# A change to a kernel

A Trainium2 kernel in raw Bass. Each change is traced through the code before it is run; then its result is given, and at the end why.

## The kernel

This version passes the check below. Parts that the changes do not touch are left out, as marked.

~~~python
import math
from contextlib import ExitStack
import numpy as np
import concourse.bass as bass
from concourse import mybir
F32 = mybir.dt.float32
F32R = mybir.dt.float32r
U32 = mybir.dt.uint32
I32 = mybir.dt.int32
ALU = mybir.AluOpType
ACT = mybir.ActivationFunctionType
AX = mybir.AxisListType.X
P = 128
class Signal:
    def __init__(self, sem, step=1):
        self.sem, self.step, self.base = sem, step, 0
        self.inc = sem, step
    def __call__(self, n):
        return self.sem, self.base + n * self.step
    def ends(self, n):
        self.base += n * self.step
def build(nc, a, out):
    B, S, D = a["x"].shape
    T = B * S
    NT = T // P
    TB = S // P
    GW = 4 * P
    NG = T // GW
    PE, DVE, SCL, POOL, SP = nc.tensor, nc.vector, nc.scalar, nc.gpsimd, nc.sync
    with ExitStack() as ctx:
        def sb(name, shape, dt=F32, scope=ctx):
            return scope.enter_context(nc.sbuf_tensor(name, shape, dt))
        def signal(name, step=1):
            return Signal(ctx.enter_context(nc.semaphore(name)), step)
        banks = ctx.enter_context(nc.psum_tensor("banks", [P, 8, 512], F32))
        bank = [banks[:, n, :] for n in range(8)]
        x = sb("x", [P, NT, D])
        ROW = D + 12
        rows_x = sb("rows_x", [P, NT, ROW])
        xn = rows_x[:, :, 0:D]
        xnT = sb("xnT", [P, T])
        ident = sb("ident", [P, P])
        ident2 = sb("ident2", [P, 64])
        headmask = sb("headmask", [P, 16])
        blockones = sb("blockones", [P, P])
        iota_e = sb("iota_e", [P, 32])
# ... lines 47 to 54 stand in the diff
        mv = sb("mv", [P, NT, 2])
        rstd = sb("rstd", [P, NT])
        x_loaded = [signal(f"x_loaded{g}", 16) for g in range(NG)]
        small_loaded, route_loaded = signal("small_loaded", 16), signal("route_loaded", 16)
        pool_const, dve_const = signal("pool_const"), signal("dve_const")
# ... lines 60 to 62 left out
        def load_x(g):
            SP.dma_start(x[:, 4 * g:4 * g + 4, :], xr[:, 4 * g:4 * g + 4, :]).then_inc(*x_loaded[g].inc)
# ... lines 65 to 73 left out
        SCL.dma_start(temp[:, :], a["temp"].rearrange("(o a) -> o a", o=1).broadcast_to([P, 1])).then_inc(*route_loaded.inc)
# ... lines 75 to 80 left out
        bo1 = load_small("bo", [P, D], a["bo"].rearrange("(o d) -> o d", o=1).broadcast_to([P, D]))
        smalls = small_loaded(n_small[0])
        def constants():
            POOL.memset(ident[:, :], 0.0).then_inc(*pool_const.inc)
            POOL.memset(ident2[:, :], 0.0).then_inc(*pool_const.inc)
            POOL.memset(headmask[:, :], 1.0).then_inc(*pool_const.inc)
            POOL.iota(iota_e[:, :], pattern=[[1, 32]], base=0, channel_multiplier=0,
# ... lines 88 to 96 stand in the diff
            POOL.iota(rows_x[:, :, D + 4:D + 8], pattern=[[4 * P, NT], [1, 4]], base=0, channel_multiplier=4,
                      allow_small_or_imprecise_dtypes=True).then_inc(*pool_const.inc)
            POOL.wait_ge(*pool_const(10))
            POOL.affine_select(out=ident[:, :], in_=ident[:, :], compare_op=ALU.not_equal, fill=1.0,
                               base=0, pattern=[[-1, P]], channel_multiplier=1).then_inc(*pool_const.inc)
            for n, base in enumerate((0, -64)):
                POOL.affine_select(out=ident2[:, :], in_=ident2[:, :], compare_op=ALU.not_equal, fill=1.0,
                                   base=base, pattern=[[-1, 64]], channel_multiplier=1).then_inc(*pool_const.inc)
                POOL.wait_ge(*pool_const(12 + n))
            POOL.affine_select(out=headmask[:, :], in_=headmask[:, :], compare_op=ALU.is_ge, fill=0.0,
                               base=0, pattern=[[-8, 16]], channel_multiplier=1).then_inc(*pool_const.inc)
            POOL.wait_ge(*pool_const(14))
            POOL.affine_select(out=headmask[:, :], in_=headmask[:, :], compare_op=ALU.is_ge, fill=0.0,
                               base=7, pattern=[[8, 16]], channel_multiplier=-1).then_inc(*pool_const.inc)
            POOL.memset(mhalf[:, :], -0.5).then_inc(*pool_const.inc)
            POOL.affine_select(out=before[:, :], in_=ones[:, :], compare_op=ALU.is_ge, fill=0.0,
                               base=-1, pattern=[[1, P]], channel_multiplier=-1).then_inc(*pool_const.inc)
            POOL.wait_ge(*pool_const(17))
            for n in range(2):
                POOL.affine_select(out=upto[:, 32 * n:32 * n + 32], in_=ones[0:32, 0:32], compare_op=ALU.is_ge, fill=0.0,
                                   base=-n, pattern=[[1, 32]], channel_multiplier=-1).then_inc(*pool_const.inc)
                POOL.wait_ge(*pool_const(18 + n))
            DVE.memset(blockones[0:64, 0:64], 1.0).then_inc(*dve_const.inc)
            DVE.memset(blockones[0:64, 64:P], 0.0).then_inc(*dve_const.inc)
# ... lines 121 to 133 stand in the diff
            instruction.then_inc(*dve_chain.inc)
            links["dve"] += 1
            DVE.wait_ge(*dve_chain(links["dve"]))
# ... lines 137 to 143 left out
        def keep_warm(n, b):
            for _ in range(n):
                PE.matmul(b[:, 0:P], ident[:, :], ident[:, :], start=True, stop=True)
        var_ready, rstd_ready, xn_ready = signal("var_ready"), signal("rstd_ready"), signal("xn_ready")
        xT_transposed, xT_ready = signal("xT_transposed"), signal("xT_ready")
        class Norm:
# ... lines 150 to 179 left out
            def copy(self, g):
                SCL.wait_ge(*self.transposed(g))
                SCL.copy(xnT[:, g * GW:(g + 1) * GW], bank[6][:, :]).then_inc(*xT_ready.inc)
# ... lines 183 to 193 left out
        sg = [sb(f"sg{p}", [P, GW]) for p in range(2)]
        hT = [sb(f"hT{p}", [P, GW]) for p in range(2)]
# ... lines 196 to 200 left out
        gate_done, up_done, down_done = signal("gate_done"), signal("up_done"), signal("down_done")
# ... lines 202 to 210 left out
        class FFN0:
            E = 8
# ... lines 213 to 232 left out
            def route(n):
# ... lines 234 to 273 left out
                DV(DVE.tensor_reduce(out=total, in_=w, axis=AX, op=ALU.add))
                DV(DVE.tensor_scalar(total, total, 1e-8, 2.0, ALU.max, ALU.mult))
                DV(DVE.reciprocal(total, total))
# ... lines 277 to 285 stand in the diff
        zeroed = signal("zeroed", 16)
        def clear_sorted_rows():
            for c in range(NE * T // (16 * P)):
                SP.dma_start(sorted_rows[c * 16 * P:(c + 1) * 16 * P, :].rearrange("(p r) w -> p r w", r=16),
                             zeros[:, :].unsqueeze(1).broadcast_to([P, 16, ROW])).then_inc(*zeroed.inc)
        class Routed:
            loaded = signal("routed_loaded", 16)
            w, scratch = sb("routed_w", [P, NE, 3 * P]), sb("routed_scratch", [P, 64 * P])
        routed = Routed()
# ... lines 295 to 300 left out
                return piece if len(shape) == 1 else piece.rearrange("p (a b) -> p a b", b=shape[1])
            return part
        mask_ready, rank_mm, rows_ready, dispatched = signal("mask_ready"), signal("rank_mm"), signal("rows_ready"), signal("dispatched", 16)
# ... lines 304 to 319 stand in the diff
            PE.matmul(ps, expert.high[:, n, :], x_low[:, cols], start=False, stop=False)
            return PE.matmul(ps, expert.low[:, n, :], x_high[:, cols], start=False, stop=True)
        class Sorted:
            def __init__(self, name, scope, norm, splits, steps, ins, outs, another):
                def own_sb(n, shape, dt=F32):
                    return sb(f"{n}_{name}", shape, dt, scope)
                self.own_sb, self.scope, self.norm, self.another = own_sb, scope, norm, another
# ... lines 327 to 342 stand in the diff
                        exp=5, rank=5, weights=6, rows=6, low=7, count=7, tiles=8, table=9)
            SPREAD = dict(SOON, top=5, hot=6, counted=6, rank=6, weights=7, rows=7, low=9)
            def scalar_split(self, g):
                cols = slice(g * GW, (g + 1) * GW)
                SCL.wait_ge(*up_done(self.first // NG * (g + 1)))
                SCL.wait_ge(*self.norm.ready(g))
                SCL.copy(x_high[:, cols], xnT[:, cols]).then_inc(*x_high_ready.inc)
# ... lines 350 to 352 left out
            def pool_dispatch(self, g, power_after):
                POOL.wait_ge(*rows_ready(g + 1))
                for i in range(4 * TOPK):
                    if i == power_after and g < NG - 1:
                        self.norm.power(g + 1)
                    POOL.indirect_dma_start(sorted_rows, bass.IndirectOffsetOnAxis(self.row_of[:, g, i:i + 1], 0),
                                            rows_x[:, 4 * g + i // TOPK, :], None).then_inc(*dispatched.inc)
            def vector_group(self, g, updated):
# ... lines 361 to 386 left out
                so_far, chosen = self.so_far, self.chosen
# ... lines 388 to 411 left out
            def vector_low(self, g):
                cols = slice(g * GW, (g + 1) * GW)
                DVE.wait_ge(*x_high_ready(self.splits + g + 1))
                DVE.tensor_tensor(x_low[:, cols], xnT[:, cols], x_high[:, cols], ALU.subtract).then_inc(*sorted_low_ready.inc)
            def tensor_logits(self, g):
# ... lines 417 to 421 left out
                for t in range(4):
                    cols = slice((4 * g + t) * P, (4 * g + t + 1) * P)
# ... lines 424 to 426 left out
            def tensor_rank(self, g):
# ... lines 428 to 431 left out
                if g:
                    PE.wait_ge(*rows_ready(g))
                    PE.matmul(rank, ones[:, :], self.so_far[:, g, :].unsqueeze(1).broadcast_to([P, 4, NE]),
                              start=False, stop=False, skip_group_check=True)
                for t in range(3):
                    last = PE.matmul(rank[:, (t + 1) * NE:P], ones[:, :], mask[:, 4 * g + t, :].unsqueeze(1).broadcast_to([P, 3 - t, NE]),
# ... lines 438 to 479 stand in the diff
                PE.wait_ge(*rows_ready(NG))
                PE.matmul(bank[7][0:32, 0:1], self.so_far[:, NG, :], ones[:, 0:1], start=True, stop=True).then_inc(*count_mm.inc)
                yield
                PE.wait_ge(*tiles_ready(1))
                PE.matmul(bank[7][:, 0:64], self.spread32[:, 1, :], upto[:, :], start=True, stop=True)
# ... lines 485 to 493 stand in the diff
                if s > 1:
                    SCL.wait_ge(*hidden_done(s - 1))
                SCL.activation(sg[s % 2][:, :], bank[s % 2][:, :], ACT.Silu).then_inc(*silu_done.inc)
            def vector_shared(self, s):
                DVE.wait_ge(*silu_done(s + 1))
                DVE.wait_ge(*up_done(s + 1))
                if s > 1:
                    DVE.wait_ge(*down_done(s - 1))
                DVE.tensor_tensor(hT[s % 2][:, :], sg[s % 2][:, :], bank[2 + s % 2][:, :], ALU.mult).then_inc(*hidden_done.inc)
            def vector_shared_add(self, g):
                xg = x[:, 4 * g:4 * g + 4, :]
                DVE.wait_ge(*down_done(self.first + 4 * g + 4))
                DVE.scalar_tensor_tensor(out=xg, in0=bank[4 + g % 2][:, :].rearrange("p (j d) -> p j d", d=D), scalar=0.5,
                                         in1=xg, op0=ALU.mult, op1=ALU.add).then_inc(*shared_added.inc)
            def tensor_gate_up(self, s, experts, loads):
                g, e = divmod(s - self.first, SHARED)
                q, cols = s % 2, slice(g * GW, (g + 1) * GW)
# ... lines 511 to 516 left out
                product3(bank[q][:, :], experts[e], 0, cols).then_inc(*gate_done.inc)
                if s > 1:
                    PE.wait_ge(*hidden_done(s - 1))
                product3(bank[2 + q][:, :], experts[e], 1, cols).then_inc(*up_done.inc)
            def tensor_down(self, s, experts):
                g, e = divmod(s - self.first, SHARED)
                PE.wait_ge(*hidden_done(s + 1))
                if e == 0 and g > 1:
                    PE.wait_ge(*shared_added(g - 1))
                elif e == 0 and self.first:
                    PE.wait_ge(*scaled_done(self.first - 1 + g))
                for j in range(4):
                    last = PE.matmul(bank[4 + g % 2][:, j * P:(j + 1) * P], hT[s % 2][:, j * P:(j + 1) * P], experts[e].w[:, 2, :],
                                     start=e == j == 0, stop=e == j == SHARED - 1, skip_group_check=True)
                last.then_inc(*down_done.inc)
            def tiles(self):
                own_sb, table = self.own_sb, self.table
                tile = [own_sb(f"tile{p}", [P, 4, ROW]) for p in range(3)]
# ... lines 535 to 572 stand in the diff
                        if q > 2:
# ... lines 574 to 589 stand in the diff
                                     ).then_inc(*back_loaded[g].inc)
                def pool_engine():
# ... lines 592 to 598 stand in the diff
                                                    y[q % 6][:, i * P:(i + 1) * P], None).then_inc(*returned[q % 6].inc)
                def scalar_engine():
                    def silu_half(n):
# ... lines 602 to 653 stand in the diff
                        DVE.tensor_copy(t[0][:, half_cols[n]], bank[n][:, half_cols[n]]).then_inc(*t_ready.inc)
                    def evict_t(q):
                        DVE.wait_ge(*quad(tT_mm, q))
                        if q > 1:
                            DVE.wait_ge(*quad(pair_mm, q - 2))
                        DVE.tensor_copy(t[q % 2][:, :], bank[q % 2][:, :]).then_inc(*t_ready.inc)
                    def goals(q):
# ... lines 661 to 667 stand in the diff
                        if q > 2:
# ... lines 669 to 680 stand in the diff
                        else:
                            DVE.wait_ge(*left(rows_mm, q))
                        if q > 5:
                            DVE.wait_ge(*returned[q % 6](4 * (q // 6)))
                        n = those.stop - those.start
                        DVE.wait_ge(*goal_ready(q + 1))
                        DVE.tensor_tensor(y[q % 6][:, P * those.start:P * those.stop].rearrange("p (i d) -> p i d", d=P), rows_of_y(q, those),
                                          part[q % 3][:, those, 1].unsqueeze(2).broadcast_to([P, n, P]), ALU.mult).then_inc(*rows_out_ready.inc)
                    evict_t_half(0)
                    evict_t_half(1)
# ... lines 691 to 697 stand in the diff
                    weighted_y(0, halves[1])
                    DVE.wait_ge(*quad(silu_ready, 1))
                    hidden(1)
                    evict_t(2)
                    goals(2)
# ... lines 703 to 719 stand in the diff
                    PE.wait_ge(*table_ready(1))
                    PE.wait_ge(*routed.loaded(8))
                    def transposes(q, those=range(4)):
# ... lines 723 to 821 stand in the diff
                scalar_engine()
                vector_engine()
                tensor_engine()
                self.pair = [home[:, :].rearrange("p (t d) -> p t d", d=D) for home in sg + hT]
                self.back, self.back_here = back, [s(1) for s in back_loaded]
                last_but_two = QUADS - 3
                self.all_but_last = returned[last_but_two % 6](4 * (last_but_two // 6 + 1))
                self.paired, self.combined = ([s(g + 1) for g in range(NG)] for s in (pair_added, combined))
                for s in (mask_ready, rank_mm, rows_ready, shared_added, combined, sorted_low_ready, pair_added):
                    s.ends(NG)
# ... lines 832 to 848 stand in the diff
                POOL.wait_ge(*self.back_here[g])
                POOL.tensor_tensor(self.pair[g], self.back[g][:, :, 2, :], self.back[g][:, :, 3, :], ALU.add).then_inc(*pair_added.inc)
            def vector_sum(self, g):
                xg, b = x[:, 4 * g:4 * g + 4, :], self.back[g]
                DVE.wait_ge(*self.back_here[g])
                half = routed.scratch[:, 8 * P * g:8 * P * (g + 1)].rearrange("p (t n d) -> p t n d", n=2, d=D)
# ... lines 855 to 884 left out
        def ffn0(updated, outer, norm, srt=None, following=None):
# ... lines 886 to 892 left out
            rows, STEPS = FFN0.E, NG * FFN0.E
            steps = STEPS + (4 * SHARED if srt else 0)
# ... lines 895 to 931 left out
            def pool_engine():
                def low(g):
                    cols = slice(g * GW, (g + 1) * GW)
# ... lines 935 to 1015 left out
            def vector_engine():
                def split(g):
                    cols = slice(g * GW, (g + 1) * GW)
                    DVE.wait_ge(*norm.ready(g))
                    DVE.tensor_copy(x_high[:, cols], xnT[:, cols]).then_inc(*x_high_ready.inc)
                def hidden(s):
                    DVE.wait_ge(*silu_done(s + 1))
                    DVE.wait_ge(*up_done(s + 1))
                    if s > 1:
                        DVE.wait_ge(*down_done(s - 1))
                    DVE.tensor_tensor(hT[s % 2][:, :], sg[s % 2][:, :], bank[2 + s % 2][:, :], ALU.mult).then_inc(*hidden_done.inc)
# ... lines 1027 to 1992 left out
    rows = lambda w: w.reshape(4, P, w.shape[1])
# ... lines 1994 to 2015 left out
~~~

## The check

Each version is built for the chip and then run in the instruction-level simulator with its race detector on. The run must end, and the outputs must be finite and agree with the reference within bounds. A version can fail by a data race, a semaphore race, a deadlock, NaN or inf, wrong values, a read of memory that it has not written, or a refusal by the build. The simulator fills memory that was never written with NaN and refuses most reads of bytes that still belong to an earlier tile.

## Change 1, to the kernel above

~~~diff
--- before.py
+++ after.py
@@ -47,8 +47,8 @@
         mhalf = sb("mhalf", [P, NT])
         ones, before = sb("ones", [P, P]), sb("before", [P, P])
         upto = sb("upto", [32, 64])
-        steps64 = sb("steps64", [32, 32])
-        own2, row64, spare = sb("own2", [P, 2]), sb("row64", [P, 1]), sb("spare", [P, P])
+        steps128 = sb("steps128", [32, 16])
+        own, spare = sb("own", [P, 1]), sb("spare", [P, P])
         zeros = sb("zeros", [P, ROW])
         off_center, primed = sb("off_center", [P, 1]), sb("primed", [P, 1])
         stats = sb("stats", [P, NT, 6])
@@ -88,9 +88,9 @@
                       allow_small_or_imprecise_dtypes=True).then_inc(*pool_const.inc)
             POOL.memset(ones[:, :], 1.0).then_inc(*pool_const.inc)
             POOL.memset(zeros[:, :], 0.0).then_inc(*pool_const.inc)
-            POOL.iota(steps64[:, :], pattern=[[64, 32]], base=0, channel_multiplier=0,
+            POOL.iota(steps128[:, :], pattern=[[P, 16]], base=0, channel_multiplier=0,
                       allow_small_or_imprecise_dtypes=True).then_inc(*pool_const.inc)
-            POOL.iota(own2[:, :], pattern=[[1, 2]], base=0, channel_multiplier=2,
+            POOL.iota(own[:, :], pattern=[[0, 1]], base=0, channel_multiplier=1,
                       allow_small_or_imprecise_dtypes=True).then_inc(*pool_const.inc)
             POOL.iota(spare[:, :], pattern=[[P, P]], base=4 * T, channel_multiplier=1,
                       allow_small_or_imprecise_dtypes=True).then_inc(*pool_const.inc)
@@ -121,13 +121,9 @@
             DVE.memset(blockones[64:P, 0:64], 0.0).then_inc(*dve_const.inc)
             DVE.memset(blockones[64:P, 64:P], 1.0).then_inc(*dve_const.inc)
             DVE.memset(off_center[:, :], 0.5 - CENTER).then_inc(*dve_const.inc)
-            DVE.wait_ge(*pool_const(8))
-            DVE.tensor_scalar(row64[:, :], own2[:, 0:1], 0.5, None, ALU.mult).then_inc(*dve_const.inc)
-            DVE.wait_ge(*dve_const(6))
-            DVE.tensor_scalar(row64[64:P, :], row64[64:P, :], -64.0, None, ALU.add).then_inc(*dve_const.inc)
             for engine in (PE, SCL, DVE, POOL, SP):
                 engine.wait_ge(*pool_const(19))
-                engine.wait_ge(*dve_const(7))
+                engine.wait_ge(*dve_const(5))
         dve_chain, pool_chain = signal("dve_chain"), signal("pool_chain")
         links = {"dve": 0, "pool": 0}
         def DV(instruction):
@@ -277,9 +273,8 @@
                 DVE.tensor_tensor(wtab[:, ids, 0:8], w, all8(total), ALU.mult).then_inc(*wtab_ready.inc)
                 yield "weights"
         NE, TOPK, SHARED = 32, 4, 4
-        ROWS = P // 2
-        PAIRS_OF_TILES = (T * TOPK // ROWS + NE) // 2
-        QUADS = PAIRS_OF_TILES // 4
+        TILES = T * TOPK // P + NE - 1
+        QUADS = (TILES + 3) // 4
         SLOT, GOAL_WEIGHT, WEIGHT = slice(D, D + TOPK), slice(D + TOPK, ROW), slice(D + 2 * TOPK, ROW)
         sorted_rows = nc.dram_tensor("sorted_rows", (NE * T, ROW), F32, kind="Internal").ap()
         expert_rows = nc.dram_tensor("expert_rows", (TOPK * T + 4 * QUADS * P, D), F32, kind="Internal").ap()
@@ -304,16 +299,15 @@
         count_mm, tiles_ready, upto_mm, spread_ready, spread_mm, table_ready = (
             signal(n) for n in ("count_mm", "tiles_ready", "upto_mm", "spread_ready", "spread_mm", "table_ready"))
         tile_loaded, returned = ([signal(f"{n}{p}", 16) for p in range(m)] for n, m in (("tile_loaded", 3), ("returned", 6)))
-        tT_mm, t_ready, goal_ready, odd_ready = (signal(n) for n in ("tT_mm", "t_ready", "goal_ready", "odd_ready"))
-        pair_mm, silu_ready, hr_ready, hrT_mm, hrT_ready = (signal(n) for n in ("pair_mm", "silu_ready", "hr_ready", "hrT_mm", "hrT_ready"))
+        tT_mm, t_ready, goal_ready, w_here = (signal(n) for n in ("tT_mm", "t_ready", "goal_ready", "w_here"))
+        pair_mm, silu_ready, h_ready = (signal(n) for n in ("pair_mm", "silu_ready", "h_ready"))
         rows_mm, rows_out_ready = signal("rows_mm"), signal("rows_out_ready")
         back_loaded = [signal(f"back_loaded{g}", 16) for g in range(NG)]
         head_loaded = signal("head_loaded", 16)
         pair_added = signal("pair_added")
         shared_added, combined = signal("shared_added"), signal("combined")
-        pe_register = [PE.alloc_register(f"pe_expert{n}") for n in range(8)]
         act_register = [SCL.alloc_register(f"act_expert{n}") for n in range(8)]
-        sp_register = [SP.alloc_register(f"sp_row{n}") for n in range(16)]
+        sp_register = [SP.alloc_register(f"sp_row{n}") for n in range(8)]
         hot, product, mask = (r[n] for n in "bcd")
         def product3(ps, expert, n, cols):
             PE.matmul(ps, expert.high[:, n, :], x_high[:, cols], start=True, stop=False)
@@ -327,16 +321,14 @@
                 self.splits, self.first, self.steps, self.ins, self.outs = splits, steps, steps + 4 * SHARED, ins, outs
                 self.so_far = own_sb("so_far", [P, NG + 1, NE])
                 self.place, self.row_of = own_sb("place", [P, 4 * TOPK]), own_sb("row_of", [P, NG, 4 * TOPK], U32)
-                self.column, self.tiles_of = own_sb("column", [32, 2]), own_sb("tiles_of", [32, 32])
+                self.column, self.tiles_of = own_sb("column", [32, 2]), own_sb("tiles_of", [32, 16])
                 self.spread32 = product[0:32, :, :].rearrange("p t e -> p (t e)")[:, 0:2 * P].rearrange("p (c j) -> p c j", j=P)
-                self.diagonal = hot[:, :, :].rearrange("p t e -> p (t e)")[:, 0:6 * PAIRS_OF_TILES].rearrange(
-                    "p (h c j) -> p h c j", h=2, c=3)
-                self.chosen = own_sb("chosen", [P, NE])
-                self.within, self.opened = own_sb("within", [P, 2, NE]), own_sb("opened", [P, 2, NE])
-                self.found, self.facts = own_sb("found", [P, 2, 3, NE]), own_sb("facts", [P, 2, 4])
+                self.diagonal = hot[:, :, :].rearrange("p t e -> p (t e)")[:, 0:3 * P].rearrange("p (c j) -> p c j", j=P)
+                self.chosen, self.opened = own_sb("chosen", [P, NE]), own_sb("opened", [P, NE])
+                self.found, self.facts = own_sb("found", [P, 3, NE]), own_sb("facts", [P, 4])
                 self.power, self.whole = own_sb("power", [P, 4, TOPK]), own_sb("whole", [P, 4, TOPK])
-                self.table = own_sb("table", [1, 2, 2, PAIRS_OF_TILES], I32)
-                self.expert_at, self.spare_at, self.valid = (own_sb(n, [P, PAIRS_OF_TILES]) for n in ("expert_at", "spare_at", "valid"))
+                self.table = own_sb("table", [1, 2, P], I32)
+                self.expert_at, self.spare_at, self.valid = (own_sb(n, [P, P]) for n in ("expert_at", "spare_at", "valid"))
             VECTOR = ("variance", "normalised", "scores", "top", "hot", "counted", "weights", "rows")
             TABLES = ("count", "tiles", "table")
             SOON = dict(variance=0, normalised=1, transposes=2, copy=3, logits=3, split=4, scores=4, top=4, hot=5, counted=5,
@@ -438,42 +430,36 @@
                                      start=False, stop=t == 2, skip_group_check=True)
                 last.then_inc(*rank_mm.inc)
             def vector_tables(self):
-                column, tiles_of, spread32, within, opened = self.column, self.tiles_of, self.spread32, self.within, self.opened
+                column, tiles_of, spread32, chosen, opened = self.column, self.tiles_of, self.spread32, self.chosen, self.opened
                 found, facts, diagonal, valid = self.found, self.facts, self.diagonal, self.valid
                 DVE.wait_ge(*count_mm(1))
                 DV(DVE.tensor_copy(column[:, 0:1], bank[7][0:32, 0:1]))
-                DV(DVE.tensor_scalar(tiles_of[:, :], steps64[:, :], column[:, 0:1], None, ALU.is_lt))
+                DV(DVE.tensor_scalar(tiles_of[:, :], steps128[:, :], column[:, 0:1], None, ALU.is_lt))
                 DV(DVE.tensor_reduce(out=column[:, 1:2], in_=tiles_of[:, :], axis=AX, op=ALU.add))
                 DVE.tensor_scalar(spread32[:, 0, :], ones[0:32, :], column[:, 0:1], None, ALU.mult)
                 DVE.tensor_scalar(spread32[:, 1, :], ones[0:32, :], column[:, 1:2], None, ALU.mult).then_inc(*tiles_ready.inc)
                 yield
                 DVE.wait_ge(*upto_mm(1))
-                for h in range(2):
-                    DVE.tensor_scalar(within[:, h, :], bank[7][:, 0:32], own2[:, h:h + 1], None, ALU.is_le)
-                    last = DVE.tensor_scalar(opened[:, h, :], bank[7][:, 32:64], own2[:, h:h + 1], None, ALU.is_le)
-                DV(last)
-                DV(DVE.tensor_tensor(within[:, :, :], opened[:, :, :], within[:, :, :], ALU.subtract))
-                DVE.tensor_tensor(found[:, :, 0, :], iota_e[:, :].unsqueeze(1).broadcast_to([P, 2, NE]), within[:, :, :], ALU.mult)
-                for h in range(2):
-                    last = DVE.tensor_tensor(found[:, h, 1:3, :], bank[7][:, 32:96].rearrange("p (c e) -> p c e", e=NE),
-                                             within[:, h, :].unsqueeze(1).broadcast_to([P, 2, NE]), ALU.mult)
-                DV(last)
-                DV(DVE.tensor_reduce(out=facts[:, :, 0:3], in_=found[:, :, :, :], axis=AX, op=ALU.add))
-                DV(DVE.tensor_tensor(facts[:, :, 3], own2[:, :], facts[:, :, 1], ALU.subtract))
-                DV(DVE.tensor_scalar(facts[:, :, 3], facts[:, :, 3], float(ROWS), None, ALU.mult))
-                DVE.scalar_tensor_tensor(out=facts[:, :, 1], in0=facts[:, :, 0], scalar=float(T), in1=facts[:, :, 3], op0=ALU.mult, op1=ALU.add)
-                DV(DVE.tensor_tensor(facts[:, :, 2], facts[:, :, 2], facts[:, :, 3], ALU.subtract))
-                for h in range(2):
-                    for n in range(3):
-                        last = DVE.tensor_scalar(diagonal[:, h, n, :], ident[:, 0:PAIRS_OF_TILES], facts[:, h, n:n + 1], None, ALU.mult)
+                DVE.tensor_scalar(chosen[:, :], bank[7][:, 0:32], own[:, 0:1], None, ALU.is_le)
+                DV(DVE.tensor_scalar(opened[:, :], bank[7][:, 32:64], own[:, 0:1], None, ALU.is_le))
+                DV(DVE.tensor_tensor(chosen[:, :], opened[:, :], chosen[:, :], ALU.subtract))
+                DVE.tensor_tensor(found[:, 0, :], iota_e[:, :], chosen[:, :], ALU.mult)
+                DV(DVE.tensor_tensor(found[:, 1:3, :], bank[7][:, 32:96].rearrange("p (c e) -> p c e", e=NE),
+                                     chosen[:, :].unsqueeze(1).broadcast_to([P, 2, NE]), ALU.mult))
+                DV(DVE.tensor_reduce(out=facts[:, 0:3], in_=found[:, :, :], axis=AX, op=ALU.add))
+                DV(DVE.tensor_scalar(facts[:, 3:4], own[:, :], facts[:, 1:2], float(P), ALU.subtract, ALU.mult))
+                DVE.scalar_tensor_tensor(out=facts[:, 1:2], in0=facts[:, 0:1], scalar=float(T), in1=facts[:, 3:4], op0=ALU.mult, op1=ALU.add)
+                DV(DVE.tensor_tensor(facts[:, 2:3], facts[:, 2:3], facts[:, 3:4], ALU.subtract))
+                for n in range(3):
+                    last = DVE.tensor_scalar(diagonal[:, n, :], ident[:, :], facts[:, n:n + 1], None, ALU.mult)
                 last.then_inc(*spread_ready.inc)
                 yield
                 DVE.wait_ge(*spread_mm(1))
-                spread = bank[7][:, 0:6 * PAIRS_OF_TILES].rearrange("p (h c j) -> p h c j", h=2, c=3)
-                DVE.tensor_copy(self.table[0:1, :, :, :], spread[0:1, :, 0:2, :].rearrange("o h c j -> o c h j"))
-                DV(DVE.tensor_scalar(valid[:, :], spread[:, 0, 2, :], row64[:, 0:1], None, ALU.is_gt))
-                DVE.scalar_tensor_tensor(out=self.expert_at[:, :], in0=spread[:, 0, 0, :], scalar=1.0, in1=valid[:, :], op0=ALU.add, op1=ALU.mult)
-                DVE.scalar_tensor_tensor(out=self.spare_at[:, :], in0=spread[:, 0, 2, :], scalar=row64[:, 0:1], in1=spare[:, 0:PAIRS_OF_TILES],
+                spread = bank[7][:, 0:3 * P].rearrange("p (c j) -> p c j", j=P)
+                DVE.tensor_copy(self.table[0:1, :, :], spread[0:1, 0:2, :])
+                DV(DVE.tensor_scalar(valid[:, :], spread[:, 2, :], own[:, 0:1], None, ALU.is_gt))
+                DVE.scalar_tensor_tensor(out=self.expert_at[:, :], in0=spread[:, 0, :], scalar=1.0, in1=valid[:, :], op0=ALU.add, op1=ALU.mult)
+                DVE.scalar_tensor_tensor(out=self.spare_at[:, :], in0=spread[:, 2, :], scalar=own[:, 0:1], in1=spare[:, :],
                                          op0=ALU.is_le, op1=ALU.mult).then_inc(*table_ready.inc)
                 yield
             def tensor_tables(self):
@@ -485,9 +471,8 @@
                 PE.matmul(bank[7][:, 64:96], self.spread32[:, 0, :], ident[0:32, 0:32], start=True, stop=True).then_inc(*upto_mm.inc)
                 yield
                 PE.wait_ge(*spread_ready(1))
-                of_tile = self.diagonal[:, :, :, :].rearrange("p h c j -> p h (c j)")
-                PE.matmul(bank[7][0:64, 0:6 * PAIRS_OF_TILES], ones[:, 0:64], of_tile[:, :, :].rearrange("p h c -> p (h c)"), start=True, stop=True)
-                PE.matmul(bank[7][64:P, 0:3 * PAIRS_OF_TILES], ones[:, 0:64], of_tile[:, 1, :], start=True, stop=True).then_inc(*spread_mm.inc)
+                PE.matmul(bank[7][:, 0:3 * P], ones[:, :], self.diagonal[:, :, :].rearrange("p c j -> p (c j)"),
+                          start=True, stop=True).then_inc(*spread_mm.inc)
                 yield
             def scalar_shared(self, s):
                 SCL.wait_ge(*gate_done(s + 1))
@@ -535,38 +520,34 @@
                 goal = own_sb("goal", [P, 4 * QUADS], U32)
                 match, both = own_sb("match", [P, 4, TOPK]), own_sb("both", [P, 4, 2, TOPK])
                 part = [own_sb(f"part{p}", [P, 4, 2]) for p in range(3)]
-                odd = [routed.scratch[:, p * 12 * P:(p + 1) * 12 * P].rearrange("p (i c) -> p i c", i=4) for p in range(3)]
+                here = [routed.scratch[:, p * 12 * P:(p + 1) * 12 * P].rearrange("p (i c) -> p i c", i=4) for p in range(3)]
                 t = [own_sb(f"t{p}", [P, GW]) for p in range(2)]
-                h = [own_sb(f"h{p}", [P, GW]) for p in range(2)]
                 y = [own_sb(f"y{p}", [P, GW]) for p in range(6)]
                 back = [home.rearrange("p (t n d) -> p t n d", n=TOPK, d=D)
                         for home in (xnT[:, :], r_home[:, :, :, :].rearrange("p a t e -> p (a t e)"), x_high[:, :].bitcast(F32), x_low[:, :].bitcast(F32))]
-                def pairs(q):
-                    b = 2 + 2 * (q % 2)
-                    return banks[:, b:b + 2, :].rearrange("p b (i c) -> p (b i) c", c=2 * P)
-                halves = [slice(0, 2), slice(2, 4)]
+                def tiles_of_quad(q):
+                    return min(4, TILES - 4 * q)
+                def gate(q, cols=slice(0, GW)):
+                    return bank[4 if q % 2 or q == 0 and cols.start >= 2 * P else 2][:, cols]
+                def up(q, cols=slice(0, GW)):
+                    return bank[5 if q % 2 or q == 0 and cols.start >= 2 * P else 3][:, cols]
                 half_cols = [slice(0, 2 * P), slice(2 * P, GW)]
                 def quad(signal_of_quad, q):
                     return signal_of_quad(q + 2)
                 def left(signal_of_quad, q, half=1):
                     return signal_of_quad(2 * q + half + 1 if q < 2 else q + 3)
                 def loaded(q):
-                    return tile_loaded[q % 3](8 * (q // 3) + (8 if q % 3 else 4))
+                    return tile_loaded[q % 3](4 * (q // 3) + (4 if q % 3 else 2))
                 def bank_of_rows(q, i):
                     return bank[i // 2 if q == 0 else q % 2][:, i * P:(i + 1) * P]
-                def bank_of_hT(q, i):
-                    return bank[4 if q == 0 and i > 1 else 6][:, i * P:(i + 1) * P]
+                halves = [slice(0, 2), slice(2, 4)]
                 def bank_of_y(q, i):
-                    return bank[0 if q < 2 and i > 1 else 7][:, i * P:(i + 1) * P]
+                    return bank[6 + q % 2][:, i * P:(i + 1) * P]
                 def rows_of_y(q, those):
-                    return bank[0 if q < 2 and those.start else 7][:, P * those.start:P * those.stop].rearrange("p (i d) -> p i d", d=P)
-                LATER = 8
+                    return bank[6 + q % 2][:, P * those.start:P * those.stop].rearrange("p (i d) -> p i d", d=P)
                 def sync_engine():
-                    def load_rows(q):
-                        for h in range(2):
-                            SP.load(sp_register[8 * h:8 * h + 8], table[0:1, 1, h, 4 * q:4 * q + 8])
                     SP.wait_ge(*table_ready(1))
-                    load_rows(0)
+                    SP.load(sp_register, table[0:1, 1, 0:8])
                     SP.wait_ge(*down_done(self.steps))
                     SP.wait_ge(*dispatched(4 * TOPK * NG))
                     for q in range(QUADS):
@@ -574,16 +555,15 @@
                             SP.wait_ge(*quad(tT_mm, q - 3))
                             SP.wait_ge(*goal_ready(q - 2))
                         if q > 0 and q % 2 == 0:
-                            load_rows(q)
+                            SP.load(sp_register, table[0:1, 1, 4 * q:4 * q + 8])
                         for i in range(4):
-                            for h in range(2):
-                                row = SP.snap(sp_register[8 * h + 4 * (q % 2) + i], min_val=0, max_val=NE * T - ROWS)
-                                SP.dma_start(tile[q % 3][ROWS * h:ROWS * h + ROWS, i, :], sorted_rows[bass.ds(row, ROWS), :]).then_inc(
-                                    *(head_loaded if q == 0 and i > 1 else tile_loaded[q % 3]).inc)
+                            row = SP.snap(sp_register[4 * (q % 2) + i], min_val=0, max_val=NE * T - P)
+                            SP.dma_start(tile[q % 3][:, i, :], sorted_rows[bass.ds(row, P), :]).then_inc(
+                                *(head_loaded if q == 0 and i > 1 else tile_loaded[q % 3]).inc)
                         if q == 3 and self.another:
                             load_experts(kept, a["ffn1_w"][0:4, :, :, :], 0)
                     for p in range(6):
-                        SP.wait_ge(*returned[p](4 * len(range(p, QUADS, 6))))
+                        SP.wait_ge(*returned[p](sum(tiles_of_quad(q) for q in range(p, QUADS, 6))))
                     for g in range(NG):
                         SP.dma_start(back[g].rearrange("p t n d -> p t (n d)"),
                                      expert_rows[g * TOPK * GW:(g + 1) * TOPK * GW, :].rearrange("(t p n) d -> p t (n d)", p=P, n=TOPK)
@@ -592,7 +572,7 @@
                     for q in range(QUADS):
                         POOL.wait_ge(*goal_ready(q + 1))
                         POOL.wait_ge(*left(rows_out_ready, q, 0 if q < 2 else 1))
-                        for i in range(4):
+                        for i in range(tiles_of_quad(q)):
                             if q < 2 and i == 2:
                                 POOL.wait_ge(*left(rows_out_ready, q))
                             POOL.indirect_dma_start(expert_rows, bass.IndirectOffsetOnAxis(goal[:, 4 * q + i:4 * q + i + 1], 0),
@@ -602,52 +582,37 @@
                         SCL.wait_ge(*pair_mm(n + 1))
                         if n == 0:
                             SCL.wait_ge(*hidden_done(self.steps))
-                        SCL.activation(sg[0][:, half_cols[n]].rearrange("p (i n) -> p i n", n=P), pairs(0)[:, halves[n], 0:P],
-                                       ACT.Silu).then_inc(*silu_ready.inc)
-                    def evict_hT_half(n):
-                        SCL.wait_ge(*hrT_mm(n + 1))
-                        if n == 0:
-                            SCL.wait_ge(*down_done(self.steps))
-                        SCL.copy(hT[0][:, half_cols[n]], bank[(6, 4)[n]][:, half_cols[n]]).then_inc(*hrT_ready.inc)
+                        SCL.activation(sg[0][:, half_cols[n]], gate(0, half_cols[n]), ACT.Silu).then_inc(*silu_ready.inc)
                     expert = {}
                     def experts_of(q):
-                        SCL.load(act_register, table[0:1, 0, 1, 4 * q:4 * q + 8])
+                        SCL.load(act_register, table[0:1, 0, 4 * q:4 * q + 8])
                         for i in range(8):
                             expert[4 * q + i] = SCL.snap(act_register[i], min_val=0, max_val=NE - 1)
-                    def odd_weights(q):
+                    def weights(q):
                         if q % 2 == 0:
                             experts_of(q)
                         if q > 2:
                             SCL.wait_ge(*left(rows_mm, q - 3))
                         for i in range(4):
-                            last = SCL.copy(odd[q % 3][:, i, :], routed.w[:, bass.ds(expert[4 * q + i], 1), :].rearrange("p o c -> p (o c)"))
-                        last.then_inc(*odd_ready.inc)
+                            last = SCL.copy(here[q % 3][:, i, :], routed.w[:, bass.ds(expert[4 * q + i], 1), :].rearrange("p o c -> p (o c)"))
+                        last.then_inc(*w_here.inc)
                     def silu(q):
                         SCL.wait_ge(*quad(pair_mm, q))
                         if q > 1:
-                            SCL.wait_ge(*quad(hr_ready, q - 2))
-                        SCL.activation(sg[q % 2][:, :].rearrange("p (i n) -> p i n", n=P), pairs(q)[:, :, 0:P], ACT.Silu).then_inc(*silu_ready.inc)
-                    def evict_hT(q):
-                        SCL.wait_ge(*quad(hrT_mm, q))
-                        if q > 1:
-                            SCL.wait_ge(*left(rows_mm, q - 2))
-                        SCL.copy(hT[q % 2][:, :], bank[6][:, :]).then_inc(*hrT_ready.inc)
+                            SCL.wait_ge(*quad(h_ready, q - 2))
+                        SCL.activation(sg[q % 2][:, :], gate(q), ACT.Silu).then_inc(*silu_ready.inc)
                     SCL.wait_ge(*table_ready(1))
                     SCL.wait_ge(*routed.loaded(8))
-                    odd_weights(0)
-                    odd_weights(1)
+                    weights(0)
+                    weights(1)
                     silu_half(0)
                     silu_half(1)
-                    evict_hT_half(0)
-                    evict_hT_half(1)
-                    odd_weights(2)
+                    weights(2)
                     silu(1)
-                    evict_hT(1)
                     for n in range(2, QUADS):
                         if n + 1 < QUADS:
-                            odd_weights(n + 1)
+                            weights(n + 1)
                         silu(n)
-                        evict_hT(n)
                 def vector_engine():
                     def evict_t_half(n):
                         DVE.wait_ge(*tT_mm(n + 1))
@@ -661,7 +626,7 @@
                         rows, js = tile[q % 3], slice(4 * q, 4 * q + 4)
                         DVE.wait_ge(*loaded(q))
                         if q == 0:
-                            DVE.wait_ge(*head_loaded(4))
+                            DVE.wait_ge(*head_loaded(2))
                         DV(DVE.tensor_tensor(match[:, :, :], rows[:, :, SLOT], self.expert_at[:, js].unsqueeze(2).broadcast_to([P, 4, TOPK]), ALU.is_equal))
                         DV(DVE.tensor_tensor(both[:, :, :, :], rows[:, :, GOAL_WEIGHT].rearrange("p i (c n) -> p i c n", n=TOPK),
                                              match[:, :, :].unsqueeze(2).broadcast_to([P, 4, 2, TOPK]), ALU.mult))
@@ -669,12 +634,10 @@
                             DVE.wait_ge(*left(rows_out_ready, q - 3))
                         DV(DVE.tensor_reduce(out=part[q % 3][:, :, :], in_=both[:, :, :, :], axis=AX, op=ALU.add))
                         DVE.tensor_tensor(goal[:, js], part[q % 3][:, :, 0], self.spare_at[:, js], ALU.add).then_inc(*goal_ready.inc)
-                    def hidden(q, those=slice(0, 4)):
+                    def hidden(q, cols=slice(0, GW)):
                         if q > 1:
-                            DVE.wait_ge(*quad(hrT_mm, q - 2))
-                        cols = slice(P * those.start, P * those.stop)
-                        DVE.tensor_tensor(h[q % 2][:, cols].rearrange("p (i n) -> p i n", n=P), sg[q % 2][:, cols].rearrange("p (i n) -> p i n", n=P),
-                                          pairs(q)[:, those, P:2 * P], ALU.mult).then_inc(*hr_ready.inc)
+                            DVE.wait_ge(*left(rows_mm, q - 2))
+                        DVE.tensor_tensor(hT[q % 2][:, cols], sg[q % 2][:, cols], up(q, cols), ALU.mult).then_inc(*h_ready.inc)
                     def weighted_y(q, those=slice(0, 4)):
                         if q < 2:
                             DVE.wait_ge(*left(rows_mm, q, those.start // 2))
@@ -691,7 +654,9 @@
                     goals(0)
                     for n in range(2):
                         DVE.wait_ge(*silu_ready(n + 1))
-                        hidden(0, halves[n])
+                        if n == 0:
+                            DVE.wait_ge(*down_done(self.steps))
+                        hidden(0, half_cols[n])
                     evict_t(1)
                     goals(1)
                     weighted_y(0, halves[0])
@@ -703,17 +668,13 @@
                     weighted_y(1, halves[0])
                     weighted_y(1, halves[1])
                     for n in range(2, QUADS):
-                        if n >= LATER and n + 1 < QUADS:
+                        if n + 1 < QUADS:
                             evict_t(n + 1)
-                        if n == 3:
-                            weighted_y(2)
                         DVE.wait_ge(*quad(silu_ready, n))
                         hidden(n)
-                        if n > 3:
+                        if n > 2:
                             weighted_y(n - 1)
                         if n + 1 < QUADS:
-                            if n < LATER:
-                                evict_t(n + 1)
                             goals(n + 1)
                     weighted_y(QUADS - 1)
                 def tensor_engine():
@@ -723,99 +684,58 @@
                         for i in those:
                             last = PE.transpose(bank_of_rows(q, i), tile[q % 3][:, i, 0:D], ident[:, :])
                         last.then_inc(*tT_mm.inc)
-                    expert = {}
-                    def experts_of(q):
-                        PE.load(pe_register, table[0:1, 0, 0, 4 * q:4 * q + 8])
-                        for i in range(8):
-                            expert[4 * q + i] = PE.snap(pe_register[i], min_val=0, max_val=NE - 1)
-                    def weights(q, i, h, cols):
-                        if h:
-                            return odd[q % 3][:, i, cols]
-                        return routed.w[:, bass.ds(expert[4 * q + i], 1), cols].rearrange("p o c -> p (o c)")
-                    def gate_up_rows(q, those=range(4), counts=True):
+                    def gate_up_rows(q, those=range(4)):
                         if those.start == 0:
-                            PE.wait_ge(*odd_ready(q + 1))
+                            PE.wait_ge(*w_here(q + 1))
                         for i in those:
-                            for h in range(2):
-                                rows = slice(i * P + ROWS * h, i * P + ROWS * h + ROWS)
-                                last = PE.matmul(pairs(q)[ROWS * h:ROWS * h + ROWS, i, :], t[q % 2][:, rows], weights(q, i, h, slice(0, 2 * P)),
+                            rows = slice(i * P, (i + 1) * P)
+                            for n, ps in enumerate((gate(q, rows), up(q, rows))):
+                                last = PE.matmul(ps, here[q % 3][:, i, n * P:(n + 1) * P], t[q % 2][:, rows],
                                                  start=True, stop=True)
-                        if counts:
-                            last.then_inc(*pair_mm.inc)
-                    def transposes_h(q, those=range(4)):
-                        for i in those:
-                            last = PE.transpose(bank_of_hT(q, i), h[q % 2][:, i * P:(i + 1) * P], ident[:, :])
-                        last.then_inc(*hrT_mm.inc)
+                        last.then_inc(*pair_mm.inc)
                     def down_rows(q, those=range(4)):
                         for i in those:
-                            for h in range(2):
-                                rows = slice(i * P + ROWS * h, i * P + ROWS * h + ROWS)
-                                last = PE.matmul(bank_of_y(q, i)[ROWS * h:ROWS * h + ROWS, :], hT[q % 2][:, rows], weights(q, i, h, slice(2 * P, 3 * P)),
-                                                 start=True, stop=True)
+                            last = PE.matmul(bank_of_y(q, i), hT[q % 2][:, i * P:(i + 1) * P], here[q % 3][:, i, 2 * P:3 * P], start=True, stop=True)
                         last.then_inc(*rows_mm.inc)
-                    experts_of(0)
                     keep_busy(2, bank[0])
                     PE.wait_ge(*dispatched(4 * TOPK * NG))
                     keep_busy(2, bank[0])
                     PE.wait_ge(*loaded(0))
                     transposes(0, range(2))
-                    PE.wait_ge(*head_loaded(4))
+                    PE.wait_ge(*head_loaded(2))
                     transposes(0, range(2, 4))
                     PE.wait_ge(*t_ready(1))
                     gate_up_rows(0, range(2))
                     PE.wait_ge(*t_ready(2))
+                    PE.wait_ge(*shared_added(NG))
                     gate_up_rows(0, range(2, 4))
-                    PE.wait_ge(*shared_added(NG))
-                    PE.wait_ge(*hr_ready(1))
-                    transposes_h(0, range(2))
                     PE.wait_ge(*loaded(1))
                     transposes(1)
-                    PE.wait_ge(*hr_ready(2))
-                    transposes_h(0, range(2, 4))
-                    PE.wait_ge(*hrT_ready(1))
+                    PE.wait_ge(*h_ready(1))
                     down_rows(0, range(2))
-                    PE.wait_ge(*hrT_ready(2))
+                    PE.wait_ge(*h_ready(2))
                     down_rows(0, range(2, 4))
                     PE.wait_ge(*quad(t_ready, 1))
-                    gate_up_rows(1, range(2), False)
-                    gate_up_rows(1, range(2, 4))
+                    gate_up_rows(1)
                     PE.wait_ge(*loaded(2))
-                    PE.wait_ge(*left(rows_out_ready, 0))
                     transposes(2)
-                    keep_warm(3, bank[1])
-                    PE.wait_ge(*quad(hr_ready, 1))
-                    transposes_h(1)
                     for n in range(2, QUADS):
-                        if n % 2 == 0:
-                            experts_of(n)
                         PE.wait_ge(*quad(t_ready, n))
-                        PE.wait_ge(*quad(hr_ready, n - 2))
-                        gate_up_rows(n, range(2), False)
-                        if n > 3:
-                            gate_up_rows(n, range(2, 4))
-                        if n < LATER:
-                            PE.wait_ge(*quad(hrT_ready, n - 1))
-                            PE.wait_ge(*left(rows_out_ready, n - 2))
-                            if n == 2:
-                                down_rows(1, range(2))
-                                down_rows(1, range(2, 4))
-                            else:
-                                down_rows(n - 1)
-                        if n < 4:
-                            gate_up_rows(n, range(2, 4))
+                        PE.wait_ge(*quad(h_ready, n - 2))
+                        gate_up_rows(n)
                         if n + 1 < QUADS:
                             PE.wait_ge(*loaded(n + 1))
-                            if n == 3:
-                                PE.wait_ge(*left(rows_out_ready, 1))
                             transposes(n + 1)
-                        if n >= LATER:
-                            PE.wait_ge(*quad(hrT_ready, n - 1))
-                            PE.wait_ge(*left(rows_out_ready, n - 2))
+                        PE.wait_ge(*quad(h_ready, n - 1))
+                        if n > 2:
+                            PE.wait_ge(*left(rows_out_ready, n - 3))
+                        if n == 2:
+                            down_rows(1, range(2))
+                            down_rows(1, range(2, 4))
+                        else:
                             down_rows(n - 1)
-                        PE.wait_ge(*quad(hr_ready, n))
-                        transposes_h(n)
-                    PE.wait_ge(*quad(hrT_ready, QUADS - 1))
-                    PE.wait_ge(*left(rows_out_ready, QUADS - 2))
+                    PE.wait_ge(*quad(h_ready, QUADS - 1))
+                    PE.wait_ge(*left(rows_out_ready, QUADS - 3))
                     down_rows(QUADS - 1)
                 sync_engine()
                 pool_engine()
@@ -832,17 +752,17 @@
                 for s in (count_mm, tiles_ready, upto_mm, spread_ready, spread_mm, table_ready):
                     s.ends(1)
                 dispatched.ends(4 * TOPK * NG)
-                for s in (goal_ready, odd_ready):
+                for s in (goal_ready, w_here):
                     s.ends(QUADS)
-                for s in (tT_mm, t_ready, pair_mm, silu_ready, hr_ready, hrT_mm, hrT_ready):
+                for s in (tT_mm, t_ready, pair_mm, silu_ready, h_ready):
                     s.ends(QUADS + 1)
                 for s in (rows_mm, rows_out_ready):
                     s.ends(QUADS + 2)
                 for p in range(3):
-                    tile_loaded[p].ends(8 * len(range(p, QUADS, 3)) - (0 if p else 4))
-                head_loaded.ends(4)
+                    tile_loaded[p].ends(4 * len(range(p, QUADS, 3)) - (0 if p else 2))
+                head_loaded.ends(2)
                 for p in range(6):
-                    returned[p].ends(4 * len(range(p, QUADS, 6)))
+                    returned[p].ends(sum(tiles_of_quad(q) for q in range(p, QUADS, 6)))
                 for s in back_loaded:
                     s.ends(1)
             def pool_pair(self, g):
~~~

### Trace

1. The hunks in order, without judgement.
 - Constants: `steps128` [32,16] and `own` [P,1] replace `steps64`, `own2` and `row64`. Two DVE ops and the `pool_const(8)` wait go, and `dve_const` goes from 7 to 5.
 - Sizes: `TILES = T*TOPK//P + NE - 1`, `QUADS = (TILES+3)//4`.
 - Signals: `w_here` and `h_ready` replace `odd_ready` and the `hr*` signals. The PE registers are dropped and SP keeps 8.
 - Tables: one tile per column, `diagonal` 3*P wide, `table` [1,2,P].
 - `tensor_tables`: one matmul into bank 7, columns 0:384.
 - `tiles`: `here` on `routed.scratch`, `h` dropped, `gate`/`up` on banks 2 to 5, y on banks 6 and 7.
 - SP: one 128-row DMA per tile. POOL: `tiles_of_quad` scatters. SCL: `weights` copies and silu. DVE: `hidden` writes hT. PE: new order without h transposes.
 - `ends` counts.

2. Sizes. `back` has four homes zipped with NG groups, and the old `steps64` covered 32*64 = 2048, so T = 2048, NT = 16 and NG = 4. TILES = 64+31 = 95 and QUADS = 24, against 20 before. The sum of ceil(c/128) over 32 experts that total 8192 rows is at most floor((8192+32*127)/128) = 95. The tile bound holds.

3. Constants. `pool_const` increments are replaced one for one, so `pool_const(10)` and 19 stand. DVE has four `blockones` memsets plus `off_center`, which makes 5 and matches `dve_const(5)`. The removed `pool_const(8)` wait served only `row64`, and the closing `pool_const(19)` wait covers `own` for DVE.

4. Tables. `upto` gives inclusive ends in bank 7 columns 0:32 and exclusive ends in 32:64. `opened - chosen` is therefore one-hot in the expert of tile `own`. `chosen` is written without its own chain increment, but the following `DV(...)` waits on a later instruction of the same strictly FIFO engine. Every DVE op has at most one PSUM tensor input. facts[3] = (own-first)*128, and the row number is e*2048+k*128, at most 31*2048+15*128 = 65408 = `NE * T - P`. An unused tile has row own*128 (95*128 = 12160) and a remainder of -own*128, so it is invalid. `diagonal` uses 384 columns where 480 were used. The spread matmul's 384 columns fit one bank.

5. Is space or an index exceeded? `h` frees 4096 B per partition, while the `[P,P]` tables add 3*(512-320) = 576 B. Other changes are small and mostly shrink, so the total falls. The last register load, at q = 22, reads columns 88:96 of 128. `expert_rows` has 8192+96*128 rows, and spare j up to 95 fits.

6. Loads. `tile_loaded[0]` receives 2, then 4 per trip: loaded(0)=2, loaded(3)=6. `tile_loaded[1]` gives 4 for q=1. The last ends for p=0 is 4*8-2 = 30. A tile's refill at q=3 waits for `tT_mm` 2 and `goal_ready(1)`. `returned[5]` gets 4+4+4+3 = 15, since tiles_of_quad(23)=3, and both the SP wait and `ends` use that sum. `all_but_last` is returned[3](16), from q = 3, 9, 15, 21. These counts agree.

7. Weights and algebra. `here` takes 36*P of the 64*P scratch, the same bytes as `odd`. `weights(3)` waits left(rows_mm,0)=2, which closes the refill of here[0]. The gate matmul has lhsT [D,H] and rhs [D,rows], giving [H,rows], so hT needs no transpose. Down has lhsT hT and rhs [H,D], giving [rows,D]. The math is right.

8. Banks 2 to 5. q=0 half 0 uses 2/3 and half 1 uses 4/5, after `shared_added(NG)`. q=1 reuses 4/5 after PE has waited `h_ready(2)`. q=2 uses 2/3 after quad(h_ready,0)=2. `hidden(0)` first waits `down_done(self.steps)` before overwriting hT[0]. Each half's silu and product read a bank that PE no longer writes.

9. Banks 0/1. transposes(1) writes bank 1 after t_ready(2). transposes(2) writes bank 0 after t_ready(1). transposes(n+1) follows quad(t_ready,n). t[0] for q=2 waits pair_mm(2). These are ordered.

10. Does the loop of waits deadlock? At n=2 PE needs evict_t(2), which DVE issues after hidden(1). PE then needs loaded(3), which rests on goal_ready(1) and tT_mm 2. down_rows(1) needs h_ready 3. DVE's weighted_y(1) needs rows_mm 4, and PE reaches it without anything later from DVE. At n=3 evict_t(4) needs transposes(4), and PE has h_ready(1) and t_ready(3). No cycle appears.

11. y banks across quads. down_rows(2) waits left(rows_out_ready,0)=2 before bank 6 is rewritten, and the last waits on QUADS-3. Across quads the reuse is closed.

12. y banks within a split quad. `bank_of_y` is now `bank[6 + q % 2][:, i * P:(i + 1) * P]`. The old form was `bank[0 if q < 2 and i > 1 else 7]`, which put tiles 2 and 3 of quads 0 and 1 in another bank. The split remains: `down_rows(0, range(2))` brings rows_mm to 1, then PE waits only `h_ready(2)` and `down_rows(0, range(2, 4))` writes bank 6 columns 256:512. DVE's `weighted_y(0, halves[0])` waits left(rows_mm,0,0) = 1 and reads bank 6 columns 0:256. Is the second half's write ordered with that read? PE does not wait for rows_out_ready there, and DVE does not wait for rows_mm 2 until the second half. Nothing orders them.

13. Can timing separate them for quad 0? DVE does evict_t(1) and goals(1) first, so PE may finish earlier, but no wait says so. For quad 1, `down_rows(1, range(2))` and `down_rows(1, range(2, 4))` run back to back with no wait between. rows_mm 3 releases `weighted_y(1, halves[0])` on bank 7 columns 0:256 while PE writes columns 256:512 of bank 7. PE reaches this after loaded(3) and transposes(3), by when DVE may already be sitting at the wait. All 128 partitions take part, so every quadrant is shared.

14. Do disjoint columns excuse it? The Trainium skill's PSUM page says that two engines on one bank and quadrant collide even at disjoint columns, and that PSUM must be guarded by bank rather than address. So it is a bank conflict with no ordering.

15. Weighing. Table arithmetic, counts, space and waits close, and no deadlock or unwritten read was found. The remaining fault is the unordered PE write against the DVE read in bank 6 for quad 0 and bank 7 for quad 1. The race detector is expected to report quad 0's or quad 1's half as a PSUM bank conflict. The doubt is whether it judges bank sharing at disjoint columns.

Verdict before the run: it fails with a data race (chance of passing: 13 in 100).

### Result

The version failed with a data race.

~~~text
PsumBankConflict: PSUM bank conflict (core 0): DVE READ(banks) and the earlier PE WRITE(banks) both use PSUM bank 6, partitions 0-31, and nothing orders them: the earlier instruction is PE instruction #2630 and engine DVE is only synchronized with PE instructions through #2628.
Prior Instruction I-9733 :  PE Matmult out=[dt.float32@banks_set+3456:[[4096, 128], [1, 128]]] in=[dt.float32@routed_scratch_set+1408:[[8192, 128], [1, 128]], dt.float32@hT0_set+384:[[512, 128], [1, 128]]] start_tensor_calc=True stop_tensor_calc=True tile_size=(128, 128) tile_position=(0, 0)  update:S[rows_mm]++1
Current Instruction I-9273 : DVE TensorTensor wait:S[goal_ready]>=1 out=[dt.float32@y0_0_set:[[512, 128], [1, 256]]] in=[dt.float32@banks_set+3072:[[4096, 128], [1, 256]], dt.float32@part0_0_set+1:[[8, 128], [2, 2], [0, 128]]] op=AluOpType.mult  update:S[rows_out_ready]++1
~~~

## Trying a fix

Step 12 found it. PE #2630 writes tile 3 (3456 = 3072 + 384) in bank 6; the DVE read at 3072, synchronized through #2628, counts only the first half. Both halves of `weighted_y` must wait for the whole quad; that covers step 13's bank 7 too, without holding PE.

~~~diff
--- before.py
+++ after.py
@@ -640,8 +640,5 @@
                         DVE.tensor_tensor(hT[q % 2][:, cols], sg[q % 2][:, cols], up(q, cols), ALU.mult).then_inc(*h_ready.inc)
                     def weighted_y(q, those=slice(0, 4)):
-                        if q < 2:
-                            DVE.wait_ge(*left(rows_mm, q, those.start // 2))
-                        else:
-                            DVE.wait_ge(*left(rows_mm, q))
+                        DVE.wait_ge(*left(rows_mm, q))
                         if q > 5:
                             DVE.wait_ge(*returned[q % 6](4 * (q // 6)))
~~~

The first reads now wait for `rows_mm` 2 in quad 0 and 4 in quad 1, after the last write to the shared bank. PE reaches both counts without any later DVE result, since both halves of `hidden(0)`, and later `hidden(1)` and `evict_t(2)`, come first. No increment or space total changes. `down_rows(2)` still waits for `rows_out_ready` 2. The remaining risk is a second fault that the early stop hid, perhaps in left-out lines. Chance of passing: 86 in 100.

The patched version passed the check.

The pass confirms that ordering both halves' reads after `rows_mm` 2 and 4 clears the check; the patched version was not run on a chip. It cures the fault in quads 0 and 1, though quad 1's was never reported alone. It gives up the overlap of `weighted_y` on a first half with the second half's down matmuls; `rows_mm` 1 and 3 now release no printed wait. The one-bank y layout stays.

## Why change 1 failed

The rule is the Trainium skill's PSUM page: two engines that access one bank and quadrant at the same time collide even at disjoint columns, with wrong data read and status 1004. The checker reports the same conflict. In the starting kernel, `bank[0 if q < 2 and i > 1 else 7]` kept the halves of quads 0 and 1 in different banks, which is what made a wait by halves safe. A chip would be harmed whenever the accesses overlap (not run).

The trace in hindsight. Step 12 decided it, with step 14 supplying the bank rule. In step 10 the numbers in "PE has h_ready(1) and t_ready(3)" are quads, not counts: at n=3 the waits are `quad(h_ready, 1)` = 3 and `quad(t_ready, 3)` = 5. Step 2 rests on inference for T = 2048, since the shapes are left out, and its word "zipped" is wrong for the printed code, which indexes `back[g]` for each g below NG. Step 13's quad 1 conflict in bank 7 is real by the code, but the failing run stopped at quad 0. The result settles step 15's doubt: disjoint columns in one bank are reported.

To carry over. When PSUM outputs are reassigned and a producer still signals by halves, check that the halves lie in different banks or in different quadrants of one bank, that the reader of the first half waits for the whole, or that the producer's second half waits for that reader; disjoint columns do not suffice.
